# A change to a kernel

A Trainium2 kernel in raw Bass for eight cores. Each change is traced through the code before it is run; then its result is given, and at the end why.

## The inputs

The reference program's inputs, by name, type and shape, before any split over the cores:

~~~text
x: float32 [8, 128, 512]
ctx_4096: float32 [8, 128, 512]
mask_BxSxS2_bk0: bool [8, 128, 128]
L0_attn_q_codes: int32 [512, 4096]
L0_attn_q_scales: float32 [4, 4096]
L0_attn_k_codes: int32 [512, 1024]
L0_attn_k_scales: float32 [4, 1024]
L0_attn_v_codes: int32 [512, 1024]
L0_attn_v_scales: float32 [4, 1024]
L0_attn_o_codes: int32 [4096, 512]
L0_attn_o_scales: float32 [32, 512]
L0_xattn_position_bias: float32 [32, 128, 128]
L0_xattn_ln_weight: float32 [512]
L0_xattn_w_q: float32 [4096, 512]
L0_xattn_w_k: float32 [4096, 512]
L0_xattn_w_v: float32 [4096, 512]
L0_xattn_w_out: float32 [512, 4096]
L0_ffn_gate_w: float32 [8, 512]
L0_ffn_lora_A: float32 [8, 64, 512]
L0_ffn_lora_B: float32 [8, 512, 64]
L1_attn_Wq: float32 [512, 512]
L1_attn_Wk: float32 [512, 128]
L1_attn_Wv: float32 [512, 128]
L1_attn_Wo: float32 [512, 512]
L1_xattn_Wq: float32 [512, 4096]
L1_xattn_bq: float32 [4096]
L1_xattn_Wkv: float32 [512, 2048]
L1_xattn_bkv: float32 [2048]
L1_xattn_Wo: float32 [4096, 512]
L1_xattn_bo: float32 [512]
L1_ffn_weight: float32 [512, 512]
L1_ffn_bias: float32 [512]
L1_ffn_lora_A: float32 [3, 16, 512]
L1_ffn_lora_B: float32 [3, 512, 16]
L1_ffn_lora_start_indices: int32 [4]
~~~

## The kernel

This version passes the check below. Parts that the changes do not touch are left out, as marked.

~~~python
from contextlib import ExitStack
import numpy as np
import concourse.bass as bass
from concourse import mybir
F32 = mybir.dt.float32
F32R = mybir.dt.float32r
I32 = mybir.dt.int32
U8 = mybir.dt.uint8
ALU = mybir.AluOpType
ACT = mybir.ActivationFunctionType
AX = mybir.AxisListType
CORES = 8
S = 128
D = 512
KT = D // 128
NH, HD = 32, 128
G = 4
STEPS = NH // G
NKV = 8
HW1 = D // NH
E, RANK = 8, 64
ADAPTERS, AR = 3, 16
EPS = 1e-5
MASKED = -1e30
HI, LO = 0, 1
TILE = 512
BLOCK = KT * TILE
RAW_SLOTS = 5
SPLIT_SLOTS = 5
NARROW_LAG = 3
BCAST_AHEAD = 3
SELFATT, CROSS0, NARROW, CROSS1 = 0, 1, 2, 3
NORM_OF = {SELFATT: 0, CROSS0: 1, "moe": 2, NARROW: 3, CROSS1: 4, "ffn": 5}
LATE_KV = {0: "k", 1: "v"}
# ... lines 35 to 54 left out
def block_order():
    def steps(layer):
        return [block for s in range(STEPS + 2) for block in step_blocks(layer, s)]
    return ([(SELFATT, "k", 0), (SELFATT, "v", 0)] + steps(SELFATT) + [(CROSS0, "k", 1)] + steps(CROSS0)
            + [("moe", "a", 0), (CROSS1, "k", 1), ("moe", "b", 0), (NARROW, "q", 0), (CROSS1, "v", 0), (NARROW, "o", 0)]
            + steps(CROSS1) + [("ffn", "w", 0)])
ORDER = block_order()
BLOCKS = len(ORDER)
NUMBER = {block: n for n, block in enumerate(ORDER)}
CODE_NUMBER = {}
for _n, _block in enumerate(ORDER):
    if _block[0] == SELFATT:
        CODE_NUMBER[_n] = len(CODE_NUMBER)
CODE_BLOCKS = list(CODE_NUMBER)
CODE_END = max(CODE_NUMBER) + 1
SCALE_ROWS = 64
assert len(CODE_NUMBER) * KT <= 2 * SCALE_ROWS
EARLY_ROWS = [9, 13, 19, 6 * KT]
CODE_ROWS = KT * len(CODE_NUMBER)
def rows_until(n):
    if n + 1 < len(EARLY_ROWS):
        return EARLY_ROWS[n + 1]
    return KT * len([m for m in CODE_NUMBER if m <= n + BCAST_AHEAD])
def pool_tiles(n):
    if n in CODE_NUMBER:
        return 0
    return 1 if ORDER[n][0] == CROSS0 else 2
POOL_TILES = [(n, t) for n in range(BLOCKS) for t in range(pool_tiles(n))]
POOL_LOW_BEFORE = [sum(pool_tiles(m) for m in range(n)) for n in range(BLOCKS + 1)]
def vector_parts(n):
    half = KT // 2
    return [(max(pool_tiles(n), half * h), half * (h + 1)) for h in range(2)
            if n not in CODE_NUMBER and pool_tiles(n) < half * (h + 1)]
DVE_LOW_BEFORE = [sum(len(vector_parts(m)) for m in range(n)) for n in range(BLOCKS + 1)]
SPLIT_BEFORE = [sum(m not in CODE_NUMBER for m in range(n)) for n in range(BLOCKS + 1)]
def as_f32(ap):
    return ap.bitcast(F32)
def nothing(*_):
    pass
def product(pe, out, stationary, moving, first, last, each=nothing, between=nothing):
    for kt in range(KT):
        each(HI, kt)
        for part in (HI, LO):
            pe.matmul(out, stationary(HI, kt), moving(part, kt), start=first and kt == 0 and part == HI, stop=False,
                      skip_group_check=True)
    between()
    for kt in range(KT):
        each(LO, kt)
        done = pe.matmul(out, stationary(LO, kt), moving(HI, kt), start=False, stop=last and kt == KT - 1,
                         skip_group_check=True)
    return done
def product_f32(pe, out, stationary, moving, first, last, each=nothing, between=nothing):
    for kt in range(KT):
        each(kt)
        if kt == KT // 2:
            between()
        done = pe.matmul(out, stationary(kt), moving(kt), start=first and kt == 0, stop=last and kt == KT - 1,
                         skip_group_check=True)
    return done
def heads4(ap):
    return ap.rearrange("p (h k) -> p h k", h=G)
def split_end(task):
    n = NUMBER[task]
    end = n + BCAST_AHEAD + 1
    beyond = SPLIT_SLOTS - BCAST_AHEAD
    return min(end + min(max(end + 1 - CODE_END, 0) // 2, beyond), BLOCKS)
class WeightStream:
    def __init__(self, nc, ctx, dram):
        self.dram = dram
        self.raw = ctx.enter_context(nc.sbuf_tensor("weights_raw", [128, RAW_SLOTS, BLOCK], F32))
        self.split = ctx.enter_context(nc.sbuf_tensor("weights_split", [128, SPLIT_SLOTS, 2, BLOCK], F32R))
        self.loaded = [[ctx.enter_context(nc.semaphore(f"block_loaded{i}_{half}")) for half in range(2)]
                       for i in range(RAW_SLOTS)]
        def sem(name):
            return ctx.enter_context(nc.semaphore(name))
        self.dequantized = sem("tile_dequantized")
        self.high_done = sem("half_block_high")
        self.pool_low = sem("tile_low_gpsimd")
        self.dve_low = sem("block_low_vector")
        self.used = sem("block_used")
        self.next = {"load": 0, "high": 0, "pool": 0, "dve": 0}
    def _take(self, who, end):
        first = self.next[who]
        self.next[who] = max(first, end)
        return range(first, end)
    def raw_tiles(self, n, a, z):
        return self.raw[:, n % RAW_SLOTS, a * TILE:z * TILE]
    def split_tiles(self, n, part, a, z):
        return self.split[:, n % SPLIT_SLOTS, part, a * TILE:z * TILE]
    def wait_loaded(self, eng, n, half):
        eng.wait_ge(self.loaded[n % RAW_SLOTS][half], 16 * (n // RAW_SLOTS + 1))
    def load(self, sp, end):
        for n in self._take("load", end):
            layer, kind, i = ORDER[n]
            for half in range(2):
                a, z = KT // 2 * half, KT // 2 * (half + 1)
                old = n - RAW_SLOTS
                if old in CODE_NUMBER:
                    sp.wait_ge(self.used, old + 1)
                elif old >= 0:
                    if pool_tiles(old) > a:
                        sp.wait_ge(self.pool_low, POOL_LOW_BEFORE[old] + min(pool_tiles(old), z))
                    if pool_tiles(old) < z:
                        sp.wait_ge(self.dve_low, self.vector_done(old, half))
                to = self.raw_tiles(n, a, z)
                if n in CODE_NUMBER:
                    to = to.bitcast(I32)
                sp.dma_start(to, self.dram[layer, kind][i, :, a * TILE:z * TILE]).then_inc(self.loaded[n % RAW_SLOTS][half], 16)
    def high(self, act, end, hold=0):
        half = KT // 2
        for unit in self._take("high", 2 * end - hold):
            n, h = unit // 2, unit % 2
            if n in CODE_NUMBER:
                continue
            if h == 0:
                if n >= SPLIT_SLOTS:
                    act.wait_ge(self.used, n - SPLIT_SLOTS + 1)
            self.wait_loaded(act, n, h)
            act.activation(self.split_tiles(n, HI, half * h, half * (h + 1)),
                           self.raw_tiles(n, half * h, half * (h + 1)), ACT.Copy).then_inc(self.high_done, 1)
    def low_gpsimd(self, pool, end, hold=0):
        for unit in self._take("pool", POOL_LOW_BEFORE[end] - hold):
            n, t = POOL_TILES[unit]
            pool.wait_ge(self.high_done, 2 * SPLIT_BEFORE[n] + 1 + t // 2)
            pool.tensor_tensor(self.split_tiles(n, LO, t, t + 1), self.raw_tiles(n, t, t + 1),
                               as_f32(self.split_tiles(n, HI, t, t + 1)), ALU.subtract).then_inc(self.pool_low, 1)
    def low_vector(self, dve, end):
        for n in self._take("dve", end):
            for a, z in vector_parts(n):
                dve.wait_ge(self.high_done, 2 * SPLIT_BEFORE[n] + z // 2)
                dve.tensor_tensor(self.split_tiles(n, LO, a, z), self.raw_tiles(n, a, z),
                                  as_f32(self.split_tiles(n, HI, a, z)), ALU.subtract).then_inc(self.dve_low, 1)
    def vector_done(self, n, half):
        return DVE_LOW_BEFORE[n + 1] - (half == 0 and len(vector_parts(n)) == 2)
    def wait_half_ready(self, pe, n, half):
        a, z = KT // 2 * half, KT // 2 * (half + 1)
        if pool_tiles(n) > a:
            pe.wait_ge(self.pool_low, POOL_LOW_BEFORE[n] + min(pool_tiles(n), z))
        if pool_tiles(n) < z:
            pe.wait_ge(self.dve_low, self.vector_done(n, half))
    def wait_ready(self, pe, n):
        for half in range(2):
            self.wait_half_ready(pe, n, half)
    def wait_dequantized(self, pe, n, t):
        pe.wait_ge(self.dequantized, KT * CODE_NUMBER[n] + t + 1)
    def tile(self, n, t, part):
        return self.split_tiles(n, part, t, t + 1)
def decoder(nc, a, out):
    with ExitStack() as ctx:
        def sb(name, shape, dt=F32):
            return ctx.enter_context(nc.sbuf_tensor(name, shape, dt))
        def sem(name):
            return ctx.enter_context(nc.semaphore(name))
        stream = WeightStream(nc, ctx, a["blocks"])
        used = stream.used
        x = sb("x_stream", [128, D])
        ident = sb("ident", [128, 128])
        centered = sb("centered", [128, D])
        xT = sb("xT", [128, 2, KT, S], F32R)
        stats, mean_var = sb("stats", [128, 6]), sb("mean_var", [128, 2])
        minus_half = sb("minus_half", [128, 1])
        row_sum, neg_mean, sum_squares, var_eps, radicand, factor, rstd, std = (sb(n, [128, 1]) for n in (
            "row_sum", "neg_mean", "sum_squares", "var_eps", "radicand", "factor", "rstd", "std"))
        contextT = sb("contextT", [128, 2, KT, S], F32R)
        q_tok, k_tok = sb("q_tok", [128, TILE]), sb("k_tok", [128, TILE])
        qT, kT_step = sb("qT", [128, G, S]), sb("kT_step", [128, G, S])
        v_step = sb("v_step", [128, 2, TILE])
        xT_whole, outT_whole = v_step[:, 0].rearrange("p (k t) -> p k t", k=KT), v_step[:, 1]
        kT_all, v_all = sb("kT_all", [128, NKV, S]), sb("v_all", [128, NKV * HD])
        masked_scores = sb("masked_scores", [128, TILE])
        neg_max = sb("neg_max", [128, 3, G])
        exp_sum, inv_sum = (sb(n, [128, 2, G]) for n in ("exp_sum", "inv_sum"))
        exp_sums, inv_sums = (sb(n, [128, NH]) for n in ("exp_sums", "inv_sums"))
        probs = sb("probs", [128, 2, TILE])
        probsT = sb("probsT", [128, TILE])
        outT = sb("outT", [128, 2, TILE], F32R)
        direct, crossed = sb("direct", [128, TILE]), sb("crossed", [128, TILE])
        scales = sb("scales", [128, 2, TILE], F32R)
        row_choice = sb("row_choice", [128, 64], F32R)
        cos0, sin0 = sb("cos0", [128, 2, HD]), sb("sin0", [128, 2, HD])
# ... lines 235 to 267 left out
        banks = {n: ctx.enter_context(nc.psum_tensor(n, [128, TILE], F32)) for n in (
            "y_bank", "proj0_bank", "proj1_bank", "turn0_bank", "turn1_bank", "score_bank", "probsT_bank", "outT_bank")}
        y_bank, proj0, proj1, turn0, turn1, score0, probsT_bank, outT_bank = (b[:] for b in banks.values())
        early_rows = rows_until(NUMBER[SELFATT, "q", 1] - 1)
        def bcast_bank(r):
            free = (proj1, turn1, outT_bank, probsT_bank) if r < early_rows else (proj1, turn1)
            return free[r % len(free)]
        def bcast_before(r):
            same = [old + 1 for old in range(r) if bcast_bank(old) is bcast_bank(r)]
            return same[-1] if same else 0
        norm_banks = (turn0, score0)
        gate = probsT_bank[:, 0:E]
        def slot(layer, s):
            return s % (3 if layer == NARROW else 2)
        TAILS = ((CROSS0, STEPS - 1), (CROSS1, STEPS - 1))
        HALVES = ((0, range(G // 2)), (1, range(G // 2, G)))
        def parts(layer, s):
            return HALVES if (layer, s) in TAILS else ((1, range(G)),)
        def query_parts(layer, s):
            return HALVES if (layer, s) == (CROSS1, 0) else ((1, range(G)),)
        def cols_of(heads):
            return slice(heads.start * S, heads.stop * S)
        def is_second_half(layer, s, part):
            return (layer, s) in TAILS and part == 1
        def probs_slot(layer, s):
            return (probs[:, 0], probs[:, 1], masked_scores[:])[slot(layer, s)]
        def turned_probs(layer, s, part=1):
            if layer == NARROW and s % 2:
                return y_bank, q_tok[:]
            return turn0 if is_second_half(layer, s, part) else probsT_bank, probsT[:]
        def score_bank(layer, s, part=1):
            if layer == NARROW:
                return (score0, turn1, proj0)[slot(layer, s)]
            return turn1 if is_second_half(layer, s, part) else score0
        def query_bank(layer, s, part=1):
            return turn1 if part == 1 and len(query_parts(layer, s)) > 1 else turn0
        def attend_bank(layer, s, part=1):
            return score0 if is_second_half(layer, s, part) else outT_bank
        x_loaded, ident_loaded, context_loaded = sem("x_loaded"), sem("ident_loaded"), sem("context_loaded")
# ... lines 307 to 329 left out
        outT_high, outT_ready = sem("outT_high"), sem("outT_ready")
# ... lines 331 to 339 left out
        def reader(task):
            layer, kind, _ = task
            if layer in (SELFATT, NARROW):
                return "act" if kind == "v" else "dve"
            return "dve" if kind == "v" else "act"
        def bank_of(task):
            layer, kind, i = task
            if layer == NARROW or layer == SELFATT and kind == "q":
                return proj0
            if layer == SELFATT:
                return score0 if (kind, i) == ("v", 0) else y_bank
            if layer == CROSS0:
                return (proj0, proj1)[[t for t in tasks if t[0] == CROSS0].index(task) % 2]
            return proj1 if kind in "kv" and task != (CROSS1, "v", 1) else (proj0, proj1)[i % 2 if kind == "q" else 0]
# ... lines 354 to 357 left out
        def wait_read(eng, task):
            eng.wait_ge(act_read if reader(task) == "act" else dve_read, read_count[task])
        def bank_before(task):
            before = [t for t in tasks[:tasks.index(task)] if t[0] == task[0] and bank_of(t) is bank_of(task)]
            return before[-1] if before else None
        def at(layer, s, part=1):
            return STEPS * layer + s + 1 + sum(tail < (layer, s) for tail in TAILS) + is_second_half(layer, s, part)
        first_of_norm = {(SELFATT, "k", 0), (CROSS0, "q", 0), (NARROW, "q", 0), (CROSS1, "q", 0)}
        def q_turns(layer, s, part=1):
            if layer <= CROSS0:
                return STEPS * layer + s + 1
            return 2 * STEPS + 1 + (s + 1 + part if layer == CROSS1 and s == 0 else s + 2 if layer == CROSS1 else 0)
        def outs(layer, s=0, part=1):
            if layer == "moe":
                return at(CROSS0, STEPS - 1) + 1
            if layer == NARROW:
                return outs("moe") + 1
            return at(layer, s, part) - (STEPS - 2) * (layer == CROSS1)
        def lows(layer, s=0, part=1):
            return outs(layer, s, part) - STEPS
        def at_wide(layer, s, part=1):
            return at(layer, s, part) - STEPS * (layer > NARROW)
        def inversions(layer, s, part=1):
            padded = 0 if layer == SELFATT else at(*((layer, s, part) if layer == CROSS0 else TAILS[0])) - STEPS
            return at_wide(layer, s, part) + padded
        K_TURNS = {}
        for task in tasks:
            if task[1] == "k":
                K_TURNS[task] = len(K_TURNS) + 1
        NARROW_K_TURN = len(K_TURNS) + 1
        ROTATIONS = {}
        for task in [t for t in tasks if t[0] == SELFATT and t[1] in "kq"] + [(NARROW, "q", 0)]:
# ... lines 390 to 395 left out
        def _(sp):
            def load(end):
                stream.load(sp, end)
            sp.dma_start(ident[:], a["ident"]).then_inc(ident_loaded, 16)
# ... lines 400 to 402 left out
            for to, name in ((cos0, "cos0"), (sin0, "sin0")):
                sp.dma_start(to[:], a[name]).then_inc(rope_loaded, 16)
            load(RAW_SLOTS)
            sp.dma_start(causal_raw[:], a["causal"]).then_inc(causal_loaded, 16)
# ... lines 407 to 409 left out
            for to, name in tables:
                sp.dma_start(to[:], a[name]).then_inc(tables_loaded, 16)
            load(2 * RAW_SLOTS + 1)
            for to, name in rows:
                sp.dma_start(to[:], a[name].partition_broadcast(128)).then_inc(rows_loaded, 16)
            sp.dma_start(masked_scores[:], a["contextT"]).then_inc(context_loaded, 16)
            sp.dma_start(small_raw[:], a["small"]).then_inc(small_loaded, 16)
# ... lines 417 to 431 left out
        def _(pe):
            def broadcast_row(r):
                if r % SCALE_ROWS == 0:
                    pe.wait_ge(choice_ready, 1)
                    pe.wait_ge(scales_ready, r // SCALE_ROWS + 1)
                if bcast_before(r) > 0:
                    pe.wait_ge(stream.dequantized, bcast_before(r))
                row = r % SCALE_ROWS
                pe.matmul(bcast_bank(r), row_choice[:, row:row + 1].broadcast_to([128, 128]),
                          scales[:, r // SCALE_ROWS, :], start=True, stop=True).then_inc(bcast_done, 1)
            def turn(bank, tok, last_inc, heads=range(G)):
                for h in heads:
                    last = pe.transpose(bank[:, h * 128:(h + 1) * 128], tok[:, h * 128:(h + 1) * 128], ident[:])
                last.then_inc(last_inc, 1)
            def broadcast_between(n, kt):
                if n < CODE_END:
                    first, end = rows_until(n - 1), rows_until(n)
                    for r in range(first + (end - first) * kt // 4, first + (end - first) * (kt + 1) // 4):
                        broadcast_row(r)
            def stay_busy(products):
                for _ in range(products):
                    pe.matmul(proj0, identR[:], causal4[:].rearrange("p h k -> p (h k)"), start=True, stop=True)
# ... lines 454 to 466 left out
            def wait_input(number, kt):
                if kt % 2 == 0:
                    pe.wait_ge(xT_high, 2 * number + kt // 2 + 1)
            def wait_input_low(number):
                pe.wait_ge(xT_ready, 2 * number)
            def project(task, between=nothing):
# ... lines 473 to 478 left out
                if layer == SELFATT:
                    def each_code(kt):
                        broadcast_between(n, kt)
                        if fresh:
                            wait_input(NORM_OF[layer], kt)
                        stream.wait_dequantized(pe, n, kt)
                    product_f32(pe, bank_of(task), lambda kt: xT_whole[:, kt, :], lambda kt: stream.raw_tiles(n, kt, kt + 1),
                                True, True, each_code, between).then_inc(used, 1)
                    return
                if task == (CROSS0, "k", 0):
                    pe.wait_ge(context_ready, 1)
                if task == (CROSS0, "v", 0):
                    pe.wait_ge(stream.dequantized, KT * len(CODE_NUMBER))
                src = contextT if kind in "kv" and layer in (CROSS0, CROSS1) else xT
                def each(part, kt):
                    if part == HI:
                        broadcast_between(n, kt)
                    if part == HI and kt % 2 == 0:
                        stream.wait_half_ready(pe, n, kt // 2)
                    if fresh and part == HI:
                        wait_input(NORM_OF[layer], kt)
                def before_low():
                    if fresh:
                        wait_input_low(NORM_OF[layer])
                    between()
                product(pe, bank_of(task), lambda p, kt: src[:, p, kt, :], lambda p, kt: stream.tile(n, kt, p),
                        True, True, each, before_low).then_inc(used, 1)
            def output(layer, s, between):
                n = NUMBER[layer, "o", s]
                if layer == SELFATT and s == 0:
                    wait_read(pe, (SELFATT, "v", 1))
                if layer == SELFATT:
                    def each_code(h):
                        broadcast_between(n, h)
                        if h == 0:
                            pe.wait_ge(outT_high, outs(layer, s))
                        stream.wait_dequantized(pe, n, h)
                    product_f32(pe, y_bank, lambda h: outT_whole[:, h * 128:(h + 1) * 128],
                                lambda h: stream.raw_tiles(n, h, h + 1), s == 0, s == STEPS - 1, each_code, between)\
                        .then_inc(used, 1)
                    return
                def each(part, h):
                    if part == HI and h % 2 == 0:
                        stream.wait_half_ready(pe, n, h // 2)
                    for half, heads in parts(layer, s):
                        if h == heads.start:
                            pe.wait_ge(*((outT_high, outs(layer, s, half)) if part == HI else (outT_ready, lows(layer, s, half))))
                product(pe, y_bank, lambda p, h: outT[:, p, h * 128:(h + 1) * 128], lambda p, h: stream.tile(n, h, p),
                        s == 0, s == STEPS - 1, each, between).then_inc(used, 1)
            def turn_probs(layer, s):
                for part, heads in parts(layer, s):
                    if layer == NARROW:
                        pe.wait_ge(exped, at(layer, s))
                    else:
                        pe.wait_ge(probs_ready, at_wide(layer, s, part))
                    turn(turned_probs(layer, s, part)[0], probs_slot(layer, s), probs_turned, heads)
# ... lines 535 to 590 left out
            def turn_q(layer, s):
                if layer == SELFATT:
                    pe.wait_ge(rotated, ROTATIONS[layer, "q", s])
                    if s == 0:
                        pe.wait_ge(k_ready, K_TURNS[layer, "k", 0])
                for part, heads in query_parts(layer, s):
                    if layer != SELFATT:
                        pe.wait_ge(act_read, read_count[layer, "q", s] - 1 + part)
                    turn(query_bank(layer, s, part), q_tok, q_turned, heads)
            def turn_k(task):
                layer, _, i = task
                if layer == SELFATT:
                    pe.wait_ge(rotated, ROTATIONS[task])
                else:
                    wait_read(pe, task)
                    if layer == CROSS1 and i > 0:
                        pe.wait_ge(k_ready, K_TURNS[task] - 1)
                turn(turn0 if layer == SELFATT else turn1, k_tok, k_turned)
            def turn_on_the_way(layer, s):
                if s <= STEPS:
                    turn_probs(layer, s - 1)
                if s < STEPS and layer != SELFATT:
                    turn_q(layer, s)
# ... lines 614 to 640 left out
            def whole_block(task, bank, stationary, first, last_of_sum, each=nothing, between=nothing):
                n = NUMBER[task]
                stream.wait_ready(pe, n)
                product(pe, bank, stationary, lambda p, kt: stream.tile(n, kt, p), first, last_of_sum, each, between)\
                    .then_inc(used, 1)
            def small_product(bank, cols, number, finished):
                product(pe, bank, lambda p, kt: xT[:, p, kt, :], lambda p, kt: small_w[:, p, kt, cols], True, True,
                        lambda part, kt: wait_input(number, kt) if part == HI else None,
                        lambda: wait_input_low(number)).then_inc(finished, 1)
            pe.wait_ge(ident_loaded, 16)
            for r in range(KT // 2):
# ... lines 652 to 672 left out
            turned_outT = lambda p, kt: outT[:, p, kt * 128:(kt + 1) * 128]
            pe.wait_ge(outT_high, outs("moe"))
            whole_block(("moe", "b", 0), y_bank, turned_outT, True, True,
                        between=lambda: pe.wait_ge(outT_ready, lows("moe")))
            norm(NORM_OF[NARROW])
            project((NARROW, "q", 0))
            small_product(outT_bank[:, 0:256], KV1, NORM_OF[NARROW], kv1_done)
            def turn_narrow():
                pe.wait_ge(keys_rotated, 1)
                pe.wait_ge(k_ready, K_TURNS[CROSS1, "k", 1])
                pe.transpose(turn1[:, 0:128], k_tok[:, 0:128], ident[:]).then_inc(k_turned, 1)
                pe.wait_ge(rotated, ROTATIONS[NARROW, "q", 0])
                turn(turn0, q_tok, q_turned)
# ... lines 686 to 697 left out
            stay_busy(4)
            pe.wait_ge(outT_high, outs(NARROW))
            whole_block((NARROW, "o", 0), y_bank, turned_outT, True, True,
                        between=lambda: pe.wait_ge(outT_ready, lows(NARROW)))
            norm(NORM_OF[CROSS1])
            attention(CROSS1)
            norm(NORM_OF["ffn"])
            small_product(proj0[:, 0:ADAPTERS * AR], DOWN, NORM_OF["ffn"], down_done)
            def turn_down():
                pe.wait_ge(down_ready, 1)
                pe.transpose(turn0[0:ADAPTERS * AR, 0:S], down[:], ident[:]).then_inc(down_turned, 1)
            whole_block(("ffn", "w", 0), y_bank, lambda p, kt: xT[:, p, kt, :], True, False, between=turn_down)
            pe.wait_ge(downT_ready, 1)
            pe.matmul(y_bank, downT, up_w[:], start=False, stop=True, skip_group_check=True).then_inc(y_done, 1)
        @block.scalar
        def _(act):
            def high(task, hold=0):
                stream.high(act, split_end(task), hold)
            def norm(number):
                for half in range(2):
# ... lines 718 to 727 left out
                    last.then_inc(xT_high, 1)
            def read_projection(task, to, cols=slice(0, TILE)):
                layer, kind, _ = task
                act.wait_ge(used, NUMBER[task] + 1)
                if kind == "q" or layer == SELFATT:
                    act.wait_ge(factor_ready, NORM_OF[layer] + 1)
                    act.activation(to, bank_of(task)[:, cols], ACT.Copy, scale=factor[:]).then_inc(act_read, 1)
                else:
                    act.activation(to, bank_of(task)[:, cols], ACT.Copy).then_inc(act_read, 1)
            def probs_back(layer, s):
                for part, heads in parts(layer, s):
                    act.wait_ge(probs_turned, at(layer, s, part))
                    act.activation(probsT[:, cols_of(heads)], turned_probs(layer, s, part)[0][:, cols_of(heads)], ACT.Copy)\
                       .then_inc(probsT_ready, 1)
            def exps(layer, s):
                for part, heads in parts(layer, s):
                    act.wait_ge(maxed, at(layer, s, part))
                    src = masked_scores[:] if layer == CROSS0 else score_bank(layer, s, part)
                    for h in heads:
                        sums = exp_sums[:, G * s + h:G * s + h + 1] if layer == NARROW else exp_sum[:, s % 2, h:h + 1]
                        last = act.activation(probs_slot(layer, s)[:, h * S:(h + 1) * S], src[:, h * S:(h + 1) * S], ACT.Exp,
                                              bias=neg_max[:, slot(layer, s), h:h + 1], accum_out=sums)
                    last.then_inc(exped, 1)
            def out_high(layer, s):
                for part, heads in parts(layer, s):
                    act.wait_ge(attended, at(layer, s, part))
                    to = outT_whole[:, cols_of(heads)] if layer == SELFATT else outT[:, HI, cols_of(heads)]
                    act.activation(to, attend_bank(layer, s, part)[:, cols_of(heads)], ACT.Copy)\
                       .then_inc(outT_high, 1)
            def keys_back(task):
                i = task[2]
                act.wait_ge(k_turned, K_TURNS[task])
                to = kT_all[:, G * i:G * (i + 1), :]
                if task[0] == CROSS1:
                    for h in range(G):
                        last = act.activation(to[:, h, :], turn1[:, h * S:(h + 1) * S], ACT.Identity,
                                              bias=bias_k[:, G * i + h:G * i + h + 1])
                else:
                    last = act.activation(to.rearrange("p h k -> p (h k)"), turn0, ACT.Copy)
                last.then_inc(k_ready, 1)
            def queries_back(layer, s):
                act.wait_ge(q_turned, q_turns(layer, s))
                act.activation(qT[:].rearrange("p h k -> p (h k)"), turn0, ACT.Copy).then_inc(q_ready, 1)
            def normalize(layer, s):
                act.wait_ge(inverted, inversions(layer, s))
                for h in range(G):
                    head = probs[:, s % 2, h * S:(h + 1) * S]
                    last = act.activation(head, head, ACT.Copy, scale=inv_sum[:, s % 2, h:h + 1])
                last.then_inc(probs_ready, 1)
            def read_task(task):
                layer, kind, i = task
                if kind == "k":
                    read_projection(task, k_tok[:])
                elif kind == "v":
                    read_projection(task, v_all[:, i * D:(i + 1) * D])
                else:
                    for _, heads in query_parts(layer, i):
                        read_projection(task, q_tok[:, cols_of(heads)], cols_of(heads))
            def attention(layer):
                for s in range(STEPS + 2):
# ... lines 788 to 832 left out
                    if layer == SELFATT and s == 6:
                        act.wait_ge(small_loaded, 16)
                        act.activation(small_w[:, HI], small_raw[:], ACT.Copy).then_inc(small_high, 1)
            def scales_high_part(stack):
                act.wait_ge(scales_loaded[stack], 16)
                act.activation(scales[:, stack, :], scales_raw[:, stack, :], ACT.Copy).then_inc(scales_high, 1)
            scales_high_part(0)
            act.wait_ge(x_loaded, 16)
            act.activation(centered[:], x[:], ACT.Copy, scale=-1.0 / D, accum_out=neg_mean[:]).then_inc(mean_ready, 1)
            act.wait_ge(mean_ready, 1)
            for half in range(2):
# ... lines 844 to 851 left out
            act.activation(causal4[:], causal_raw[:].unsqueeze(1).broadcast_to([128, G, S]), ACT.Copy)\
               .then_inc(causal_ready, 1)
            act.activation(identR[:], ident[:], ACT.Copy).then_inc(causal_ready, 1)
            read_task((SELFATT, "v", 0))
            keys_back((SELFATT, "k", 0))
# ... lines 857 to 871 left out
            act.wait_ge(gated, 2)
            act.activation(outT[:, HI, :], turn0, ACT.Copy).then_inc(outT_high, 1)
            keys_back((CROSS1, "k", 1))
            high((CROSS1, "k", 1))
# ... lines 876 to 882 left out
            act.wait_ge(narrow_out_turned, 1)
            act.activation(outT[:, HI, :], turn0, ACT.Copy).then_inc(outT_high, 1)
            high((NARROW, "o", 0))
            norm(NORM_OF[CROSS1])
            attention(CROSS1)
            norm(NORM_OF["ffn"])
            act.wait_ge(down_turned, 1)
            act.activation(downT, turn0[0:ADAPTERS * AR, 0:S], ACT.Copy).then_inc(downT_ready, 1)
        @block.vector
        def _(dve):
            steps_done = {stats_step: 0, gate_step: 0, adapter_step: 0}
            def chain(instruction, on):
                steps_done[on] += 1
                instruction.then_inc(on, 1)
                dve.wait_ge(on, steps_done[on])
            def dequantize(rows):
                for r in rows:
                    n, kt = CODE_BLOCKS[r // KT], r % KT
                    if kt % 2 == 0:
                        stream.wait_loaded(dve, n, kt // 2)
                    dve.wait_ge(bcast_done, r + 1)
                    raw = stream.raw_tiles(n, kt, kt + 1)
                    dve.scalar_tensor_tensor(raw, raw.bitcast(I32), 8.0, bcast_bank(r), ALU.subtract, ALU.mult)\
                       .then_inc(stream.dequantized, 1)
            def rows_during(task):
                return range(rows_until(NUMBER[task] - 1), rows_until(NUMBER[task]))
            def low(task, hold=0):
                stream.low_vector(dve, split_end(task) - hold)
            def add_y(last_block):
                dve.wait_ge(used, NUMBER[last_block] + 1)
                chain(dve.scalar_tensor_tensor(x[:], y_bank, 1.0, x[:], ALU.mult, ALU.add, accum_out=row_sum[:]), stats_step)
            def norm(number, between=nothing, before_low=nothing):
                for half in range(2) if number != NORM_OF[SELFATT] else ():
                    cols = slice(half * D // 2, (half + 1) * D // 2)
# ... lines 917 to 957 left out
            def rotate(task):
                dve.wait_ge(used, NUMBER[task] + 1)
                if ROTATIONS[task] > 1:
                    dve.wait_ge(rotated, ROTATIONS[task] - 1)
                w, n = HD, G
                table = 0 if task[1] == "q" else 1
                bank = bank_of(task).rearrange("p (h o d) -> p h o d", o=2, d=w // 2)
                to = crossed[:].rearrange("p (h o d) -> p h o d", o=2, d=w // 2)
                dve.scalar_tensor_tensor(direct[:].rearrange("p (h d) -> p h d", d=w),
                                         bank_of(task).rearrange("p (h d) -> p h d", d=w), factor[:],
                                         cos0[:, table, :].unsqueeze(1).broadcast_to([128, n, w]), ALU.mult, ALU.mult)
                for o in range(2):
                    sine = sin0[:, table, o * w // 2:(o + 1) * w // 2]
                    last = dve.scalar_tensor_tensor(to[:, :, o, :], bank[:, :, 1 - o, :], factor[:],
                                                    sine.unsqueeze(1).broadcast_to([128, n, w // 2]), ALU.mult, ALU.mult)
                last.then_inc(dve_read, 1)
            def rotate_narrow(bank, n, table, to_direct, to_crossed, counted):
                w = HW1
                src = bank.rearrange("p (h o d) -> p h o d", o=2, d=w // 2)
                to = to_crossed.rearrange("p (h o d) -> p h o d", o=2, d=w // 2)
                dve.scalar_tensor_tensor(to_direct.rearrange("p (h d) -> p h d", d=w),
                                         bank.rearrange("p (h d) -> p h d", d=w), factor[:],
                                         cos1[:, table, :].unsqueeze(1).broadcast_to([128, n, w]), ALU.mult, ALU.mult)
                for o in range(2):
                    sine = sin1[:, table, o * w // 2:(o + 1) * w // 2]
                    last = dve.scalar_tensor_tensor(to[:, :, o, :], src[:, :, 1 - o, :], factor[:],
                                                    sine.unsqueeze(1).broadcast_to([128, n, w // 2]), ALU.mult, ALU.mult)
                last.then_inc(counted, 1)
            def out_low(layer, s):
                for part, heads in parts(layer, s):
                    dve.wait_ge(outT_high, outs(layer, s, part))
                    cols = cols_of(heads)
                    dve.tensor_tensor(outT[:, LO, cols], attend_bank(layer, s, part)[:, cols], as_f32(outT[:, HI, cols]),
                                      ALU.subtract).then_inc(outT_ready, 1)
            def turned_low(layer):
                dve.wait_ge(outT_high, outs(layer))
                dve.tensor_tensor(outT[:, LO, :], turn0, as_f32(outT[:, HI, :]), ALU.subtract).then_inc(outT_ready, 1)
            def row_max(layer, s):
                for part, heads in parts(layer, s):
                    dve.wait_ge(scored, at(layer, s, part))
                    some = slice(heads.start, heads.stop)
                    scores = heads4(score_bank(layer, s, part))[:, some]
                    if layer == CROSS0:
                        masked = heads4(masked_scores[:])[:, some]
                        dve.wait_ge(head_bias_loaded[s % 3], 16 * (s // 3 + 1))
                        dve.tensor_tensor(masked, scores, head_mask[:, s % 3, some], ALU.add).then_inc(biased, 1)
                        dve.wait_ge(biased, at(layer, s, part) - STEPS)
                        scores = masked
                    dve.tensor_reduce(neg_max[:, slot(layer, s), some], scores, AX.X, ALU.max, negate=True).then_inc(maxed, 1)
            def invert(layer, s, part=1, heads=range(G)):
                dve.wait_ge(exped, at(layer, s, part))
                inv = inv_sum[:, s % 2, heads.start:heads.stop]
                dve.reciprocal(inv, exp_sum[:, s % 2, heads.start:heads.stop]).then_inc(inverted, 1)
                if layer == CROSS0:
                    dve.wait_ge(inverted, inversions(layer, s, part) - 1)
                    dve.tensor_scalar(inv, inv, row_any[:], None, ALU.mult).then_inc(inverted, 1)
            def normalize(layer, s):
                for part, heads in parts(layer, s):
                    invert(layer, s, part, heads)
                    dve.wait_ge(inverted, inversions(layer, s, part))
                    p = heads4(probs_slot(layer, s))[:, heads.start:heads.stop]
                    inv = inv_sum[:, s % 2, heads.start:heads.stop]
                    dve.tensor_tensor(p, p, inv.unsqueeze(2).broadcast_to([128, len(heads), S]), ALU.mult)\
                       .then_inc(probs_ready, 1)
# ... lines 1022 to 1029 left out
                dequantize(rows_during(tasks[0])[2:])
                if q:
                    rotate(q)
                dequantize(rows_during(tasks[1])[:2])
                low(last, hold=int(s > STEPS))
                if q:
                    low(q)
                dequantize(rows_during(tasks[1])[2:])
                if tasks[1][:2] == (SELFATT, "k"):
                    rotate(tasks[1])
                if q:
                    row_max(layer, s)
            def keys_of_step(s):
                dve.wait_ge(k_turned, K_TURNS[CROSS0, "k", s])
                dve.tensor_copy(kT_step[:].rearrange("p h k -> p (h k)"), turn1).then_inc(k_ready, 1)
            def cross_attention_step(layer, s):
                if 0 < s < STEPS and layer == CROSS0:
                    keys_of_step(s)
                if s >= 1:
                    normalize(layer, s - 1)
                if (layer, s) == (CROSS0, 0):
                    values_of_step(1)
                    row_max(layer, s)
                    low((CROSS0, "k", 1))
                if layer == CROSS0:
# ... lines 1055 to 1086 left out
            def values_of_step(s):
                dve.wait_ge(used, NUMBER[CROSS0, "v", s] + 1)
                dve.tensor_copy(v_step[:, s % 2], bank_of((CROSS0, "v", s))).then_inc(dve_read, 1)
            def choose_adapter():
                dve.wait_ge(rows_loaded, 16 * len(rows))
                chain(dve.tensor_copy(starts_f[:], starts_i[:]), adapter_step)
                chain(dve.tensor_tensor(begun[:], batch_number[:].broadcast_to([128, n_starts]), starts_f[:], ALU.is_ge),
                      adapter_step)
                chain(dve.tensor_reduce(begun_count[:], begun[:], AX.X, ALU.add), adapter_step)
                chain(dve.tensor_tensor(adapter_on[:], begun_count[:].broadcast_to([128, ADAPTERS]), adapter_number[:],
                                        ALU.is_equal), adapter_step)
            def values_back(i):
                dve.wait_ge(used, NUMBER[CROSS1, "v", i] + 1)
                dve.wait_ge(bias_v_loaded, 16)
                dve.tensor_tensor(v_all[:, i * D:(i + 1) * D], bank_of((CROSS1, "v", i)),
                                  bias_v[:, i * D:(i + 1) * D], ALU.add).then_inc(dve_read, 1)
            dve.wait_ge(ident_loaded, 16)
            dve.tensor_tensor(row_choice[:], ident[:, 0:64], ident[:, 64:128], ALU.add).then_inc(choice_ready, 1)
            def scales_low(stack):
                dve.wait_ge(scales_high, stack + 1)
                dve.tensor_tensor(scales[64:128, stack, :], scales_raw[64:128, stack, :],
                                  as_f32(scales[64:128, stack, :]), ALU.subtract).then_inc(scales_ready, 1)
# ... lines 1109 to 1159 left out
            chain(dve.tensor_tensor(shares[:], share0[:], share1[:], ALU.add), gate_step)
            dve.wait_ge(used, NUMBER["moe", "a", 0] + 1)
            dve.scalar_tensor_tensor(hidden[:].rearrange("p (e r) -> p e r", e=E),
                                     proj0.rearrange("p (e r) -> p e r", e=E), inverse[:],
# ... lines 1164 to 1169 left out
            low(("moe", "b", 0), hold=2)
            dve.wait_ge(used, NUMBER[NARROW, "q", 0] + 1)
            rotate_narrow(proj0, NH, 0, direct[:], crossed[:], dve_read)
            dve.wait_ge(kv1_done, 1)
# ... lines 1174 to 1226 left out
            def low(task, hold=0):
                stream.low_gpsimd(pool, split_end(task), hold)
            def add_rotated(task, to):
                pool.wait_ge(dve_read, read_count[task])
                pool.tensor_tensor(to[:], direct[:], crossed[:], ALU.add).then_inc(rotated, 1)
            def norm(number):
                if number == NORM_OF[SELFATT]:
                    pool.wait_ge(squares_ready, 1)
                    pool.tensor_scalar(var_eps[:], sum_squares[:], 1.0 / D, EPS, ALU.mult, ALU.add).then_inc(radicand_ready, 1)
                pool.wait_ge(radicand_ready, number + 1)
                rms = number == NORM_OF[CROSS0]
                if rms:
                    pool.tensor_tensor(factor[:], radicand[:], minus_half[:], ALU.pow).then_inc(factor_ready, 1)
                pool.tensor_tensor(rstd[:] if rms else factor[:], var_eps[:], minus_half[:], ALU.pow)\
                    .then_inc(rstd_ready if rms else factor_ready, 1)
            def add_bias(number, bias):
                pool.wait_ge(radicand_ready, number + 1)
                pool.tensor_tensor(x[:], x[:], bias[:], ALU.add).then_inc(x_biased, 1)
# ... lines 1245 to 1290 left out
def tables():
    f = np.float32
    def signed(sin):
        return np.concatenate([-sin, sin], axis=1)
# ... lines 1295 to 1297 left out
    cos0, sin0 = np.tile(np.cos(angle), (1, 2)), signed(np.sin(angle))
# ... lines 1299 to 1306 left out
    cos1, sin1 = np.tile(np.cos(phase), (1, 2)), signed(np.sin(phase))
    def query_and_key(table, width):
        return np.stack([table * f(width ** -0.5), table], axis=1).astype(f)
# ... lines 1310 to 1313 left out
def columns(w):
    n = w.shape[1] // TILE
    return np.ascontiguousarray(w.reshape(KT, 128, n, TILE).transpose(2, 1, 0, 3).reshape(n, 128, BLOCK))
def rows(w):
    n = w.shape[0] // TILE
    return np.ascontiguousarray(w.reshape(n, KT, 128, TILE).transpose(0, 2, 1, 3).reshape(n, 128, BLOCK))
def layout(t):
    c = np.ascontiguousarray
    def rotary(w):
        return w.reshape(w.shape[0], -1, HD // 2, 2).transpose(0, 1, 3, 2).reshape(w.shape[0], -1)
# ... lines 1324 to 1346 left out
    def whole(w):
        return w.reshape(KT, 128, -1).transpose(1, 0, 2)
# ... lines 1349 to 1360 left out
def batch_layout(t, b):
    c = np.ascontiguousarray
    return {"x": c(t["x"][b]),
            "contextT": c(t["ctx_4096"][b].T.reshape(KT, 128, S).transpose(1, 0, 2).reshape(128, KT * S)),
            "mask": c(t["mask_BxSxS2_bk0"][b]), "batch_number": np.full((128, 1), b, np.float32)}
def build_program(block_shapes, shapes):
    nc = bass.Bass("TRN2", target_bir_lowering=False)
    handles = {name: nc.dram_tensor(f"in_{name}", shape, dt, kind="ExternalInput").ap() for name, (shape, dt) in shapes.items()}
    handles["blocks"] = {key: nc.dram_tensor(f"weights_{key[0]}_{key[1]}", shape, dt, kind="ExternalInput").ap()
                         for key, (shape, dt) in block_shapes.items()}
    out = nc.dram_tensor("out_x", (S, D), F32, kind="ExternalOutput").ap()
    decoder(nc, handles, out)
    return nc
def named(arrays):
    return {f"in_{name}": v for name, v in arrays.items()}
def kernel(**inputs):
    from concourse.bass_utils import run_bass_kernel_spmd
    t = {name: np.asarray(v) for name, v in inputs.items()}
    blocks, shared = layout(t)
    own = [batch_layout(t, b) for b in range(CORES)]
    nc = build_program({k: (v.shape, mybir.dt.from_np(v.dtype)) for k, v in blocks.items()},
                       {k: (v.shape, mybir.dt.from_np(v.dtype)) for k, v in (shared | own[0]).items()})
    weights = {f"weights_{layer}_{kind}": v for (layer, kind), v in blocks.items()}
    r = run_bass_kernel_spmd(nc, [weights | named(shared | own[b]) for b in range(CORES)], core_ids=list(range(CORES)))
    return np.stack([r.results[b]["out_x"] for b in range(CORES)])
~~~

## The check

Each version is built for the chip and then run in the instruction-level simulator with its race detector on. The run must end, and the outputs must be finite and agree with the reference within bounds. A version can fail by a data race, a semaphore race, a deadlock, NaN or inf, wrong values, a read of memory that it has not written, or a refusal by the build. The simulator fills memory that was never written with NaN and refuses most reads of bytes that still belong to an earlier tile.

## Change 1, to the kernel above

~~~diff
--- before.py
+++ after.py
@@ -75,18 +75,22 @@
     if n + 1 < len(EARLY_ROWS):
         return EARLY_ROWS[n + 1]
     return KT * len([m for m in CODE_NUMBER if m <= n + BCAST_AHEAD])
+def whole(n):
+    return n in CODE_NUMBER and ORDER[n][1] != "o"
 def pool_tiles(n):
+    if whole(n):
+        return 0
     if n in CODE_NUMBER:
-        return 0
+        return KT
     return 1 if ORDER[n][0] == CROSS0 else 2
 POOL_TILES = [(n, t) for n in range(BLOCKS) for t in range(pool_tiles(n))]
 POOL_LOW_BEFORE = [sum(pool_tiles(m) for m in range(n)) for n in range(BLOCKS + 1)]
 def vector_parts(n):
     half = KT // 2
     return [(max(pool_tiles(n), half * h), half * (h + 1)) for h in range(2)
-            if n not in CODE_NUMBER and pool_tiles(n) < half * (h + 1)]
+            if not whole(n) and pool_tiles(n) < half * (h + 1)]
 DVE_LOW_BEFORE = [sum(len(vector_parts(m)) for m in range(n)) for n in range(BLOCKS + 1)]
-SPLIT_BEFORE = [sum(m not in CODE_NUMBER for m in range(n)) for n in range(BLOCKS + 1)]
+SPLIT_BEFORE = [sum(not whole(m) for m in range(n)) for n in range(BLOCKS + 1)]
 def as_f32(ap):
     return ap.bitcast(F32)
 def nothing(*_):
@@ -116,6 +120,8 @@
 def split_end(task):
     n = NUMBER[task]
     end = n + BCAST_AHEAD + 1
+    if end < BLOCKS and ORDER[end - 1][:2] == (SELFATT, "o"):
+        end -= 1
     beyond = SPLIT_SLOTS - BCAST_AHEAD
     return min(end + min(max(end + 1 - CODE_END, 0) // 2, beyond), BLOCKS)
 class WeightStream:
@@ -149,7 +155,7 @@
             for half in range(2):
                 a, z = KT // 2 * half, KT // 2 * (half + 1)
                 old = n - RAW_SLOTS
-                if old in CODE_NUMBER:
+                if old >= 0 and whole(old):
                     sp.wait_ge(self.used, old + 1)
                 elif old >= 0:
                     if pool_tiles(old) > a:
@@ -164,12 +170,15 @@
         half = KT // 2
         for unit in self._take("high", 2 * end - hold):
             n, h = unit // 2, unit % 2
-            if n in CODE_NUMBER:
+            if whole(n):
                 continue
             if h == 0:
                 if n >= SPLIT_SLOTS:
                     act.wait_ge(self.used, n - SPLIT_SLOTS + 1)
-            self.wait_loaded(act, n, h)
+            if n in CODE_NUMBER:
+                self.wait_dequantized(act, n, half * (h + 1) - 1)
+            else:
+                self.wait_loaded(act, n, h)
             act.activation(self.split_tiles(n, HI, half * h, half * (h + 1)),
                            self.raw_tiles(n, half * h, half * (h + 1)), ACT.Copy).then_inc(self.high_done, 1)
     def low_gpsimd(self, pool, end, hold=0):
@@ -219,7 +228,7 @@
         q_tok, k_tok = sb("q_tok", [128, TILE]), sb("k_tok", [128, TILE])
         qT, kT_step = sb("qT", [128, G, S]), sb("kT_step", [128, G, S])
         v_step = sb("v_step", [128, 2, TILE])
-        xT_whole, outT_whole = v_step[:, 0].rearrange("p (k t) -> p k t", k=KT), v_step[:, 1]
+        xT_whole = v_step[:, 0].rearrange("p (k t) -> p k t", k=KT)
         kT_all, v_all = sb("kT_all", [128, NKV, S]), sb("v_all", [128, NKV * HD])
         masked_scores = sb("masked_scores", [128, TILE])
         neg_max = sb("neg_max", [128, 3, G])
@@ -374,7 +383,7 @@
                 return outs("moe") + 1
             return at(layer, s, part) - (STEPS - 2) * (layer == CROSS1)
         def lows(layer, s=0, part=1):
-            return outs(layer, s, part) - STEPS
+            return outs(layer, s, part)
         def at_wide(layer, s, part=1):
             return at(layer, s, part) - STEPS * (layer > NARROW)
         def inversions(layer, s, part=1):
@@ -507,17 +516,9 @@
                 n = NUMBER[layer, "o", s]
                 if layer == SELFATT and s == 0:
                     wait_read(pe, (SELFATT, "v", 1))
-                if layer == SELFATT:
-                    def each_code(h):
+                def each(part, h):
+                    if part == HI:
                         broadcast_between(n, h)
-                        if h == 0:
-                            pe.wait_ge(outT_high, outs(layer, s))
-                        stream.wait_dequantized(pe, n, h)
-                    product_f32(pe, y_bank, lambda h: outT_whole[:, h * 128:(h + 1) * 128],
-                                lambda h: stream.raw_tiles(n, h, h + 1), s == 0, s == STEPS - 1, each_code, between)\
-                        .then_inc(used, 1)
-                    return
-                def each(part, h):
                     if part == HI and h % 2 == 0:
                         stream.wait_half_ready(pe, n, h // 2)
                     for half, heads in parts(layer, s):
@@ -751,8 +752,7 @@
             def out_high(layer, s):
                 for part, heads in parts(layer, s):
                     act.wait_ge(attended, at(layer, s, part))
-                    to = outT_whole[:, cols_of(heads)] if layer == SELFATT else outT[:, HI, cols_of(heads)]
-                    act.activation(to, attend_bank(layer, s, part)[:, cols_of(heads)], ACT.Copy)\
+                    act.activation(outT[:, HI, cols_of(heads)], attend_bank(layer, s, part)[:, cols_of(heads)], ACT.Copy)\
                        .then_inc(outT_high, 1)
             def keys_back(task):
                 i = task[2]
@@ -1039,6 +1039,8 @@
                     rotate(tasks[1])
                 if q:
                     row_max(layer, s)
+                if 1 <= s <= STEPS:
+                    out_low(layer, s - 1)
             def keys_of_step(s):
                 dve.wait_ge(k_turned, K_TURNS[CROSS0, "k", s])
                 dve.tensor_copy(kT_step[:].rearrange("p h k -> p (h k)"), turn1).then_inc(k_ready, 1)
~~~

### Trace

1. Hunks in order.
 - `whole(n)` is new. `pool_tiles` gives KT = 4 for a self-attention "o" block, and `vector_parts` and `SPLIT_BEFORE` follow it.
 - `split_end` drops one block when the last would be a self-attention "o".
 - `load` waits on `pool_low` for an old "o" block, where it waited on `used`.
 - `high` covers "o" blocks and waits on `dequantized`.
 - `outT_whole` is removed, and `lows` loses its `- STEPS`.
 - `output` uses the split product, `out_high` writes `outT[:, HI]`, and the DVE self-attention step gains `out_low(layer, s - 1)`.
 - Buffers and banks touched: `split`, `raw`, `outT`, `outT_bank`, `y_bank`.

2. Counts of an "o" block. `vector_parts`: 4 < 2 and 4 < 4 are both false, so the list is empty. `wait_half_ready` asks `pool_low` for base + 2, then base + 4; 4 < 4 is false, so no `dve_low` wait is made. `low_gpsimd` waits `2 * SPLIT_BEFORE[n] + 1 + t // 2`: +1 for t = 0, 1 and +2 for t = 2, 3. ACT increments `high_done` twice per non-whole block, so producer and waiter agree. The nested `whole(w)` in `layout` is local and does not replace the module function.

3. Who writes the raw bytes before `high` reads them? DVE writes `raw` in place and increments `dequantized` per tile. `high` waits for t = `half * (h + 1) - 1`, which is 1 or 3, giving KT·c + 2 or KT·c + 4. Dequantize goes in row order, so both tiles of the half are covered. Pool reads raw after `high_done`, hence after them. Closed by `self.wait_dequantized(act, n, half * (h + 1) - 1)`.

4. Reuse of raw slots. DVE rotates q between `tasks[0]` and `tasks[1]`, which fits q at even numbers and "o" at odd ones from block 7 (`step_blocks` is partly left out). Block 12 takes slot 2 from block 7: half 0 waits for two Pool tiles, half 1 for four. Each Pool tile follows the ACT read and the DVE write, and PE no longer reads raw "o" tiles. Middle trip: block 18 over 13, the same form. Last: 26 over 21. No reader is left unordered.

5. Reuse of split slots. Block 7 is in slot 2 and waits `used >= 3`; block 12 waits `used >= 8`, meaning block 7's product is finished. Block 24 over block 19 waits `used >= 20`. `.then_inc(used, 1)` sits on the last matmul, and MATMULs complete in order by the Trainium skill's TensorE page.

6. Can `high` ask for rows that PE has not yet broadcast? `rows_until(n)` is 4(n + 4) in the middle, so task n brings block n + 3.
 - Task 4 (q): end = 8, ORDER[7] is "o", so 7.
 - Task 5: end = 9, so block 7 is taken; its rows were broadcast during task 4.
 - Task 16: end = 20, cut to 19.
 - Task 17: end = 21, plus (22 - 22)//2 = 0, so 21. Block 19 is included and was broadcast in task 16.
 The cut leaves one task of slack. Whether ACT and Pool call `high` and `low` at every self-attention task lies in left-out lines (`attention`, the Pool section). DVE's visible `low(last, ...)` and `low(q)` are called step by step, but that does not settle the other two queues. This stays an open risk.

7. `outT_ready` counts. Self-attention now adds 8, one each for s = 1..8. CROSS0 s = 0: outs = 9, lows = 9. CROSS0's tail halves are 16 and 17, "moe" 18, NARROW 19, CROSS1 s = 0 is 20. All printed increments (`out_low`, `turned_low`) match `outs`. `at_wide`, `inversions` and `biased` do not use `lows`.

8. Does `out_high(s)` overwrite `outT` while it is still read? Its only wait is `attended >= at(s)`. The earlier single-buffered `outT_whole` had the same wait, so race freedom there required output(s - 1) to lie ahead of attend(s) on PE, and nothing in the diff moves either. The new reader is DVE `out_low(s - 1)`, and output(s - 1) now waits `outT_ready >= lows(s - 1)` in its LO pass. The chain is out_low(s - 1), output(s - 1), attend(s), out_high(s). It closes HI and LO alike.

9. `outT_bank`: DVE now reads it after ACT. `dve.wait_ge(outT_high, outs(...))` keeps the two engines apart on the bank. PE's attend(s) rewrites the bank only after the same chain, even if `attend` (partly left out) has no wait of its own. Broadcasts into this bank stop at `early_rows` = `rows_until(3)` = 28, in the tasks before q1.

10. Does DVE block itself at `out_low(s - 1)`? It comes after `row_max(s)` and after the last dequantize of the step. It needs attend(s - 1) and ACT's `out_high(s - 1)`. `turn_on_the_way` turns probs s - 1 in step s, so attend(s - 1) belongs to step s, and its broadcasts are already served. For s = 8 the call gives `out_low(7)`, and output(7) follows in step 9. If ACT placed `out_high(s - 1)` behind work of step s + 1 there would be a cycle; those lines are left out.

11. PE order inside `output`. All four broadcast quarters now precede `between`; earlier the fourth followed it. Row r needs the bank's previous row, r - 2. DVE dequantizes `rows_during(tasks[1])[:2]` before its `low` calls, so rows r2 and r3 can be broadcast. DVE needs `bcast_done` and the load of half 1 for the remaining two. No wait in the printed lines points back at `between`.

12. Correctness of values. The three-product split replaces the fp32 product: W_hi·o_hi, W_lo·o_hi, W_hi·o_lo. `start` is set only for s = 0, kt = 0, HI in `y_bank`, and broadcasts use other banks, so no open group's bits are cleared. The v1 result in `y_bank` is guarded by `wait_read(pe, (SELFATT, "v", 1))`.

13. Operand legality. Pool's subtraction has only SBUF operands in the form already used. ACT copies fp32 to F32R. DVE takes one PSUM and one SBUF input. No new memory is allocated.

14. Weighing. No fault follows from the printed lines. The riskiest new access is DVE's read of `outT_bank` and `outT[:, HI]` in self-attention, closed by the `outT_ready` wait in `output` ahead of attend(s). The remaining danger is a deadlock from the unseen placement of the `high`, `low` and `out_high` calls. The extra task of slack in `split_end` speaks against it. The forecast is a pass.

Verdict before the run: it passes the check (chance of passing: 66 in 100).

### Result

The version passed the check.

## Why change 1 passed

A near version deadlocked:

~~~text
DeadlockException: Deadlock detected!
simulate(): machine quiescent with 5 timeline(s) still parked — deadlock:
  Core 0: PE waits for DVE, DVE waits for PE.
  Core 0: PE is stuck at I-646 (EventSemaphore, just before kernel.py:449): tile_dequantized (Sem110) is 40 and must be >= 43. DVE I-3432 (TensorScalarPtr, kernel.py:903) would add 1, but comes 1 instruction after I-3431, where DVE is stuck; 39 more instructions would add to it.
[cut]
~~~

From that version to this one:

~~~diff
--- before.py
+++ after.py
@@ -518,4 +518,6 @@
                     wait_read(pe, (SELFATT, "v", 1))
                 def each(part, h):
+                    if part == HI:
+                        broadcast_between(n, h)
                     if part == HI and h % 2 == 0:
                         stream.wait_half_ready(pe, n, h // 2)
~~~

The riskiest place was the rewritten `output`. Its old self-attention branch also broadcast scale rows through `each_code`. The new shared `each` must do that job, and `if part == HI: broadcast_between(n, h)` does, once per quarter.

The near version lacks exactly those lines. Without them, PE serves only the other tasks' rows. The wait just before the broadcast matmul comes from `bcast_before(r)`. From row 30 on, two banks alternate, so `>= 43` means row 44 waiting for row 42 to leave its bank. The count was 40, so rows 40 to 43 were not dequantized. With the first eleven blocks all coded, as the trace takes them, `rows_until(6)` is 40 and `rows_until(7)` is 44, so these are exactly task 7's rows. DVE is stuck on `dve.wait_ge(bcast_done, r + 1)` for row 40, the instruction just before its dequantize: PE skipped the broadcasts of rows 40 to 43 and is itself held before its next one, so the count cannot rise. The message's one increment plus 39 more, added to 40, gives 80 rows, or 20 code blocks.

The deciding rule comes from the code: every row between `rows_until(n - 1)` and `rows_until(n)` must be broadcast by task n. The message confirms it. The pass also shows that the left-out `high`, `low` and `out_high` calls form no cycle in the simulator.

On a chip. No chip run of this version is shown, and a pass in the simulator leaves that open.

The trace in hindsight. The verdict was reached by the counts in steps 2 to 7 and the chain in step 8. Step 5 has one false claim: by the numbering of step 4, block 12 is a q block, which `high` skips with `if whole(n): continue`, so it makes no wait on `used`. The next user of block 7's split slot is block 17, which waits `used >= 13`; that also covers block 7, so the conclusion holds. Step 11 went through the decisive place, noting that all four quarters precede `between`, but step 14 named the `outT_bank` read as riskiest and never said that the kept broadcast is what avoids a deadlock. Steps 4, 6, 8, 9 and 10 rested partly on left-out lines: block numbers, `CODE_END` as 22, PE's order of `output` and `attend`, and the place of output(7) and `out_high`. The result settles the open doubts of steps 6 and 10 for the simulator; it does not confirm each assumed number.

To carry over. When a specialised branch is merged into a shared one, list each side job its callback did, such as broadcasting scale rows for another engine, and check that the shared callback still does it for every task in the count.
